# A change to a kernel

A Trainium2 kernel in Tile for eight cores. Each change is traced through the code before it is run; then its result is given, and at the end why.

## The inputs

From the reference program:

~~~python
kernel_name = 'mk_early_fusion_d1_tok_img256_7d6ab7'
~~~

The reference program's inputs, by name, type and shape, before any split over the cores:

~~~text
x: bfloat16 [4, 256, 64, 64]
txt: bfloat16 [4, 512, 256]
L0_tok_bases: bfloat16 [256, 3]
L0_tok_W_spline: bfloat16 [256, 768]
L0_tok_b_spline: bfloat16 [256]
L0_tok_W_base: bfloat16 [256, 256]
L0_tok_b_base: bfloat16 [256]
L0_attn_t: bfloat16 [4]
L0_attn_w_qkv: bfloat16 [256, 384]
L0_attn_mem_kv: bfloat16 [2, 4, 32, 4]
L0_attn_w_out: bfloat16 [128, 256]
L0_attn_b_out: bfloat16 [256]
L0_attn_g_out: bfloat16 [256]
L0_attn_g_pre: bfloat16 [256]
L0_ffn_W_ih: bfloat16 [1024, 256]
L0_ffn_W_hh: bfloat16 [1024, 256]
L0_ffn_b_ih: bfloat16 [1024]
L0_ffn_b_hh: bfloat16 [1024]
L0_ffn_W_lin: bfloat16 [2, 256]
L0_ffn_b_lin: bfloat16 [2]
L0_ffn_fw_att: bfloat16 [1, 256]
L0_ffn_bw_att: bfloat16 [1, 256]
~~~

## The kernel

This version passes the check below. Lines that stand in the diff are not repeated here, as marked.

~~~python
import numpy as np
import concourse.bass as bass
import concourse.tile as tile
from concourse import mybir
from concourse.kernels.custom_comms.mesh import tile_mesh_allgather_device
BF = mybir.dt.bfloat16
F32 = mybir.dt.float32
AF = mybir.ActivationFunctionType
OP = mybir.AluOpType
AX = mybir.AxisListType
GROUPS = [list(range(8))]
NT = 19
# ... lines 13 to 18 stand in the diff
def kernel(tc, ins, outs):
    nc = tc.nc
    out = outs[0]
    V, S, G, PE, SY = nc.vector, nc.scalar, nc.gpsimd, nc.tensor, nc.sync
# ... lines 23 to 34 stand in the diff
    mask_np = np.zeros((2, 128, 2), dtype=np.float32)
    mask_np[1, :, 0] = 1.0
    mask_np[0, :, 1] = 1.0
    mask_d = nc.inline_tensor(mask_np, name="k_mask")
    ident = T([128, 128], name="ident")
    bas_b = T([128, 2, 3], name="bas_b")
    wsp = T([128, 2, 768], name="wsp")
    wba = T([128, 2, 256], name="wba")
    S.dma_start(out=bas_b[:], in_=ins["L0_tok_bases"].rearrange("(t p) k -> p t k", p=128))
    S.dma_start(out=ident[:], in_=ident_d[:, :])
    S.dma_start(out=wsp[:], in_=ins["L0_tok_W_spline"].rearrange("(t p) k -> p t k", p=128))
    S.dma_start(out=wba[:], in_=ins["L0_tok_W_base"].rearrange("(t p) k -> p t k", p=128))
    pid = SY.partition_id()
    half = pid % 2
    x = ins["x"][0].rearrange("c h w -> c (h w)").rearrange("(t p) n -> p t n", p=128)
    xr = T([128, 2, 2080], name="xr")
    SY.dma_start(out=xr[:, 0, 32:2080], in_=x[:, 0, bass.ds(half * 2048, 2048)])
    SY.dma_start(out=xr[:, :, 0:32], in_=x[:, :, bass.ds((1 - half) * 2048 + 2016, 32)])
    SY.dma_start(out=xr[:, 1, 32:2080], in_=x[:, 1, bass.ds(half * 2048, 2048)])
    tbias = T([2, 256], name="tbias")
    G.dma_start(out=tbias[0:1, :], in_=ins["L0_tok_b_spline"][None, :])
    G.dma_start(out=tbias[1:2, :], in_=ins["L0_tok_b_base"][None, :])
    wqkv_n = T([128, 2, 384], name="wqkv_n")
    G.dma_start(out=wqkv_n[:], in_=ins["L0_attn_w_qkv"].rearrange("(t p) k -> p t k", p=128))
    gpre = T([128, 2], name="gpre")
    G.dma_start(out=gpre[:], in_=ins["L0_attn_g_pre"].rearrange("(t p) -> p t", p=128))
    htx = T([128, 2, 256], name="htx")
    txt = ins["txt"][0]
    SY.dma_start(out=htx[:], in_=txt[bass.ds(half * 256, 256), :].rearrange("(u p) e -> p u e", p=128))
    hx = T([64, 256], name="hx")
    SY.dma_start(out=hx[32:64, :], in_=txt[224:256, :])
    memk = T([128, 4], name="memk")
    SY.dma_start(out=memk[:], in_=ins["L0_attn_mem_kv"][0].rearrange("h d n -> (h d) n"))
    memv = T([128, 4], name="memv")
    SY.dma_start(out=memv[:], in_=ins["L0_attn_mem_kv"][1].rearrange("h d n -> (h d) n"))
    mask = T([128, 2], F32, name="mask")
    SY.dma_start(out=mask[:], in_=mask_d[bass.ds(half, 1), :, :].rearrange("o p k -> (o p) k"))
    wout = T([128, 256], name="wout")
    SY.dma_start(out=wout[:], in_=ins["L0_attn_w_out"][:, :])
    gout = T([128, 256], name="gout")
    SY.dma_start(out=gout[:], in_=ins["L0_attn_g_out"][:].partition_broadcast(128))
    bout = T([128, 256], name="bout")
    SY.dma_start(out=bout[:], in_=ins["L0_attn_b_out"][:].partition_broadcast(128))
    wih_n = T([128, 8, 256], name="wih_n")
    SY.dma_start(out=wih_n[:], in_=ins["L0_ffn_W_ih"].rearrange("(t p) k -> p t k", p=128))
    whh_n = T([128, 8, 256], name="whh_n")
    SY.dma_start(out=whh_n[:], in_=ins["L0_ffn_W_hh"].rearrange("(t p) k -> p t k", p=128))
    bihh = T([128, 2, 8], name="bihh")
    SY.dma_start(out=bihh[:, 0, :], in_=ins["L0_ffn_b_ih"].rearrange("(t p) -> p t", p=128))
    SY.dma_start(out=bihh[:, 1, :], in_=ins["L0_ffn_b_hh"].rearrange("(t p) -> p t", p=128))
    wl = T([128, 2, 2], name="wl")
    for l in range(2):
        SY.dma_start(out=wl[:, l, :], in_=ins["L0_ffn_W_lin"][l].rearrange("(t p) -> p t", p=128))
    bl = T([128, 2], name="bl")
    SY.dma_start(out=bl[:], in_=ins["L0_ffn_b_lin"][:].partition_broadcast(128))
    att = T([128, 2, 2], name="att")
    SY.dma_start(out=att[:, 0, :], in_=ins["L0_ffn_fw_att"][0].rearrange("(t p) -> p t", p=128))
    SY.dma_start(out=att[:, 1, :], in_=ins["L0_ffn_bw_att"][0].rearrange("(t p) -> p t", p=128))
    bas = T([128, 2, 3], F32, name="bas")
    V.tensor_copy(out=bas[:], in_=bas_b[:])
    ones2 = T([2, 128], name="ones2")
    V.memset(ones2[:], 1.0)
    onec = T([128, 1], name="onec")
    V.memset(onec[:], 1.0)
    nhalf = T([128, 8], F32, name="nhalf")
    G.memset(nhalf[:], -0.5)
    psx = ExitStack()
    ps = psx.enter_context(tc.psum_pool(name="ps", bufs=1))
    def P(tag, shape, bufs, dt=F32):
        return ps.tile(shape, dt, name=tag, tag=tag, bufs=bufs)
    wt = T([128, 8, 256], name="wt")
    for q in range(4):
        pt = P("pt", [128, 2, 256], 2, BF)
        for i in range(2):
            kk = q * 2 + i
            k, ct = kk // 2, kk % 2
            for et in range(2):
                if k < 3:
                    src = wsp[:, et, ct * 384:(ct + 1) * 384].rearrange("p (c k) -> p k c", k=3)[:, k, :]
                else:
                    src = wba[:, et, ct * 128:(ct + 1) * 128]
                PE.transpose(pt[:, i, et * 128:(et + 1) * 128], src, ident[:])
        V.tensor_copy(out=wt[:, q * 2:(q + 1) * 2, :], in_=pt[:])
    wr = T([128, 2, 384], name="wr")
    gpre32 = T([128, 2], F32, name="gpre32")
    V.tensor_copy(out=gpre32[:], in_=gpre[:])
    for ct in range(2):
        V.tensor_scalar(wr[:, ct, 0:128], wqkv_n[:, ct, 0:128], gpre32[:, ct:ct + 1], None, OP.mult)
        V.tensor_scalar(wr[:, ct, 128:256], wqkv_n[:, ct, 256:384], gpre32[:, ct:ct + 1], None, OP.mult)
        V.tensor_scalar(wr[:, ct, 256:384], wqkv_n[:, ct, 128:256], gpre32[:, ct:ct + 1], None, OP.mult)
    sg = T([128, 8, 16, 130], name="sg")
    sgb = T([128, 2, 4, 130], name="sgb")
# ... lines 127 to 132 stand in the diff
    kmx = T([128, 10], F32, name="kmx")
    qT = T([128, NT * 128], name="qT")
    vv = T([128, NT, 128], name="vv")
    wk = pre.enter_context(tc.sbuf_pool(name="wk", bufs=4))
    def rows(t):
        return 64 if t == 18 else 128
    def ln_pair(tiles, hsrc):
        n = len(tiles)
        t0 = tiles[0]
        r = rows(t0)
        for i, t in enumerate(tiles):
            st = wk.tile([128, 6], F32, name="st", bufs=8)
            V.bn_stats(out=st[:r, :], in_=hsrc[i])
            V.bn_aggr(out=mv[:r, t, :], in_=st[:r, :])
        tmp = wk.tile([128, 2, 2], F32, name="tmp")
        V.tensor_scalar(tmp[:r, 0, 0:n], mv[:r, t0:t0 + n, 1], 1e-5, None, OP.add)
        V.tensor_scalar(tmp[:r, 1, 0:n], mv[:r, t0:t0 + n, 1], 1e-30, None, OP.max)
        pw = wk.tile([128, 2, 2], F32, name="pw")
# ... lines 151 to 190 stand in the diff
        V.tensor_reduce(out=qsum[:r, 0:4 * n], in_=eq[:r, 0:n].rearrange("p i h d -> p (i h) d"), axis=AX.X, op=OP.add)
        qrec = wk.tile([128, 8], F32, name="qrec")
        V.reciprocal(qrec[:r, 0:4 * n], qsum[:r, 0:4 * n])
# ... lines 194 to 204 stand in the diff
            PE.matmul(dst, lhs(kk), wt[:, kk, :], start=kk == 0, stop=False)
        PE.matmul(dst, ones2[:, 0:r], tbias[:], start=False, stop=True)
    def bases(g):
        for ct in range(2):
            for k in range(3):
# ... lines 210 to 234 stand in the diff
    V.tensor_reduce(out=m3[:, 2:3], in_=memk[:], axis=AX.X, op=OP.max)
    V.tensor_scalar(nm3[:, 0:1], m3[:, 2:3], -1.0, None, OP.mult)
    ekm = T([128, 4], name="ekm")
    S.activation(ekm[:], memk[:], AF.Exp, bias=nm3[:, 0:1])
    V.tensor_reduce(out=s3[:, 2:3], in_=ekm[:], axis=AX.X, op=OP.add)
    mt = P("pt", [4, 2, 128], 2, BF)
    PE.transpose(mt[:, 0, :], ekm[:], ident[:])
    PE.transpose(mt[:, 1, :], memv[:], ident[:])
    mts = T([4, 2, 128], name="mts")
    V.tensor_copy(out=mts[:], in_=mt[:])
    cm = P("kp", [128, 128], 1)
    PE.matmul(cm[:], mts[:, 1, :], mts[:, 0, :], start=True, stop=True)
    bd = T([128, 3, 128], name="bd")
    V.memset(bd[:], 0.0)
    for h in range(4):
        sl = slice(32 * h, 32 * h + 32)
        V.tensor_copy(out=bd[sl, 2, sl], in_=cm[sl, sl])
    gout16 = T([128, 256], F32, name="gout16")
    V.tensor_scalar(gout16[:], gout[:], 16.0, None, OP.mult)
    pay = T([128, 34], F32, name="pay")
    mneg = T([128, 1], name="mneg")
    V.tensor_reduce(out=mneg[:], in_=kmx[:, 0:9], axis=AX.X, op=OP.max, negate=True)
    V.tensor_scalar(pay[:, 32:33], mneg[:], -1.0, None, OP.mult)
    mrow_p = P("kp", [1, 128], 1)
    PE.matmul(mrow_p[:], mneg[:], ident[:], start=True, stop=True)
# ... lines 260 to 276 stand in the diff
        sl = slice(32 * h, 32 * h + 32)
        V.tensor_copy(out=pay[sl, 0:32], in_=cx[sl, sl])
# ... lines 279 to 284 stand in the diff
    wih_p = T([128, 8, 256], name="wih_p")
    w0c = T([128, 8], F32, name="w0c")
    V.tensor_copy(out=w0c[:], in_=wih_n[:, :, 0])
    for j in range(8):
        V.tensor_scalar(wih_p[:, j, :], wih_n[:, j, :], w0c[:, j:j + 1], 2.0 if j in (4, 5) else 1.0, OP.subtract, OP.mult)
    V.tensor_copy(out=wih_p[:, :, 0], in_=bsum[:])
    V.tensor_scalar(whh_n[:, 4:6, :], whh_n[:, 4:6, :], 2.0, None, OP.mult)
    wihT = T([128, 2, 1024], name="wihT")
    whhT = T([128, 2, 1024], name="whhT")
    for dst, src in ((wihT, wih_p), (whhT, whh_n)):
        for ct in range(2):
            for j in range(0, 8, 4):
                pt = P("pt", [128, 512], 2, BF)
                for i in range(4):
                    PE.transpose(pt[:, i * 128:(i + 1) * 128], src[:, j + i, ct * 128:(ct + 1) * 128], ident[:])
                S.copy(out=dst[:, ct, j * 128:(j + 4) * 128], in_=pt[:])
    wlr = T([128, 2, 2, 128], name="wlr")
    wl32 = T([128, 2, 2], F32, name="wl32")
    V.tensor_copy(out=wl32[:], in_=wl[:])
    for l in range(2):
        for ct in range(2):
            V.tensor_copy(out=wlr[:, l, ct, :], in_=wl[:, l, ct:ct + 1].to_broadcast([128, 128]))
    V.tensor_scalar(wlr[:, 0], wlr[:, 0], -1.0, None, OP.mult)
    thr = T([128, 1], F32, name="thr")
    V.tensor_tensor(thr[:], bl[:, 0:1], bl[:, 1:2], OP.subtract)
    att32 = T([128, 2, 2], F32, name="att32")
    V.tensor_copy(out=att32[:], in_=att[:])
    fmb = T([128, 2], F32, name="fmb")
    V.tensor_tensor(fmb[:], att32[:, 0, :], att32[:, 1, :], OP.subtract)
    dg = T([128, 3, 2, 128], name="dg")
    nbw = T([128, 2], F32, name="nbw")
    V.tensor_scalar(nbw[:], att32[:, 1, :], -1.0, None, OP.mult)
    for ct in range(2):
        V.tensor_scalar(dg[:, 0, ct, :], ident[:], 2.0, None, OP.mult)
        V.tensor_scalar(dg[:, 1, ct, :], ident[:], att32[:, 0, ct:ct + 1], None, OP.mult)
        V.tensor_scalar(dg[:, 2, ct, :], ident[:], nbw[:, ct:ct + 1], None, OP.mult)
    pidv = V.partition_id()
    pr2 = T([128, 2, 34], F32, name="pr2")
    V.tensor_copy(out=pr2[:], in_=ev1[:, bass.ds((pidv // 2) * 2, 2), :])
    V.tensor_copy(out=m3[:, 0:2], in_=pr2[:, :, 32])
    V.tensor_copy(out=s3[:, 0:2], in_=pr2[:, :, 33])
    V.tensor_reduce(out=nm3[:, 1:2], in_=m3[:], axis=AX.X, op=OP.max, negate=True)
    a3 = T([128, 3], F32, name="a3")
    S.activation(a3[:], m3[:], AF.Exp, bias=nm3[:, 1:2])
    t3 = T([128, 3], F32, name="t3")
    V.tensor_tensor(t3[:], a3[:], s3[:], OP.mult)
    ssum = T([128, 2], F32, name="ssum")
    V.tensor_reduce(out=ssum[:, 0:1], in_=t3[:], axis=AX.X, op=OP.add)
    V.reciprocal(ssum[:, 1:2], ssum[:, 0:1])
    coef = T([128, 3], F32, name="coef")
    V.tensor_scalar(coef[:], a3[:], ssum[:, 1:2], 32.0 ** -0.5, OP.mult, OP.mult)
    for h in range(4):
        sl = slice(32 * h, 32 * h + 32)
        V.tensor_copy(out=bd[sl, 0:2, sl], in_=pr2[sl, :, 0:32])
    mp = [P(tg, [128, 256], 2) for tg in ("hp", "qv", "hp")]
    for i in range(3):
        PE.matmul(mp[i][:], bd[:, i, :], wout[:], start=True, stop=True)
    ma = T([128, 256], F32, name="ma")
    V.tensor_scalar(ma[:], mp[2][:], coef[:, 2:3], None, OP.mult)
    V.scalar_tensor_tensor(ma[:], bout[:], 0.25, ma[:], OP.mult, OP.add)
    V.scalar_tensor_tensor(ma[:], mp[0][:], coef[:, 0:1], ma[:], OP.mult, OP.add)
    mcat = T([128, 512], name="mcat")
# ... lines 347 to 458 stand in the diff
        if k >= WARM:
            hn = Hs[:, s, :, a:b]
        elif k == WARM - 1:
# ... lines 462 to 475 stand in the diff
                PE.matmul(dl[:], wlr[:, l, ct, :], Hs[:, s, ct, :], start=n == 0, stop=n == 3)
                n += 1
# ... lines 478 to 497 stand in the diff
    V.memset(oneb[:], 1.0)
# ... lines 499 to 557 stand in the diff
~~~

## The check

Each version is built for the chip and then run in the instruction-level simulator with its race detector on. The run must end, and the outputs must be finite and agree with the reference within bounds. A version can fail by a data race, a semaphore race, a deadlock, NaN or inf, wrong values, a read of memory that it has not written, or a refusal by the build. The simulator fills memory that was never written with NaN and refuses most reads of bytes that still belong to an earlier tile. Tile gives a tile its slot at its first write; tiles of one tag take their slots in the order in which the code first writes them, while other ready work may be reordered; a deadlock over slots is found when the kernel is built.

## Change 1, to the kernel above

~~~diff
--- before.py
+++ after.py
@@ -13,6 +13,7 @@
 NC = 146
 L = 16
 WARM = 24
+GATE = (0, 1, 4, 5, 2, 3, 6, 7)
 def input_shard_spec():
     b = ("core_a", "core_b")
     return {"x": (b, None, None, None), "txt": (b, None, None)}
@@ -23,12 +24,17 @@
     from contextlib import ExitStack
     es = ExitStack()
     cst = es.enter_context(tc.sbuf_pool(name="cst", bufs=1))
+    gw = es.enter_context(tc.sbuf_pool(name="gw", bufs=2))
+    prc_x = ExitStack()
+    prc = prc_x.enter_context(tc.sbuf_pool(name="prc", bufs=1))
     pre = ExitStack()
     prp = pre.enter_context(tc.sbuf_pool(name="prp", bufs=1))
-    TMP = {"xr", "wsp", "wba", "wqkv_n", "htx", "hx", "wih_n", "whh_n", "wt", "sg", "sgb", "hy", "xnT", "qT", "vv", "ek", "sgh",
-           "wih_p", "gout", "gout16", "bd", "wr", "mcat", "ma", "bout", "wout", "hb"}
+    TMP = {"xr", "wsp", "wba", "wqkv_n", "htx", "hx", "wih_n", "whh_n", "wt", "sg", "sgb", "xnT", "vv", "ek", "sgh",
+           "wih_p", "gout", "gout16", "bd", "wr", "ma", "bout", "wout", "hb"}
+    TMC = {"hy", "qT", "mcat", "n2", "mv2"}
     def T(shape, dt=BF, name=None):
-        return (prp if name in TMP else cst).tile(shape, dt, name=name)
+        pool = prp if name in TMP else prc if name in TMC or name.startswith("x3_") else cst
+        return pool.tile(shape, dt, name=name)
     import ml_dtypes
     ident_np = np.eye(128, dtype=np.float32)
     ident_d = nc.inline_tensor(ident_np.astype(ml_dtypes.bfloat16), name="k_ident")
@@ -127,6 +133,7 @@
     xv = xr[:].rearrange("p t (c s) -> p t s c", s=16)
     mv = T([128, NT + 1, 2], F32, name="mv")
     V.memset(mv[:], 1.0)
+    rstd = T([128, NT + 1], F32, name="rstd")
     hb = T([128, NT, 256], name="hb")
     hy = T([128, NT, 256], name="hy")
     xnT = T([128, 2, NT * 128], name="xnT")
@@ -151,40 +158,34 @@
         G.tensor_tensor(pw[:r, :, 0:n], tmp[:r, :, 0:n], nhalf[:r, 0:4].rearrange("p (a b) -> p a b", b=2)[:, :, 0:n], OP.pow)
         s2 = wk.tile([128, 2], F32, name="s2")
         V.scalar_tensor_tensor(s2[:r, 0:n], pw[:r, 0, 0:n], 1.6e13, pw[:r, 1, 0:n], OP.mult, OP.min)
-        hs = wk.tile([128, 2, 2], F32, name="hs")
-        G.tensor_scalar(hs[:r, 0, 0:n], pw[:r, 0, 0:n], 1.0, None, OP.add)
-        G.tensor_tensor(hs[:r, 1, 0:n], mv[:r, t0:t0 + n, 0], pw[:r, 0, 0:n], OP.mult)
+        G.tensor_copy(out=rstd[:r, t0:t0 + n], in_=pw[:r, 0, 0:n])
         pt = P("pt", [128, 2, 2, 128], 2, BF)
         for i, t in enumerate(tiles):
             xn = wk.tile([128, 256], BF, name="xn", bufs=4)
             V.tensor_scalar(xn[:r, :], hsrc[i], mv[:r, t, 0:1], s2[:r, i:i + 1], OP.subtract, OP.mult)
             for ct in range(2):
                 PE.transpose(pt[:, ct, i, 0:r], xn[:r, ct * 128:(ct + 1) * 128], ident[:r, :r])
-        for i, t in enumerate(tiles):
-            G.tensor_scalar(hy[:r, t, :], hsrc[i], hs[:r, 0, i:i + 1], hs[:r, 1, i:i + 1], OP.mult, OP.subtract)
         w = r * n
         S.copy(out=xnT[:, :, t0 * 128:t0 * 128 + w], in_=pt[:].rearrange("p t i c -> p t (i c)")[:, :, 0:w])
-    def qkv_pair(g, tiles):
+    def kmax_pair(g, t0):
+        kp = P("kp", [128, 256], 1)
+        for ct in range(2):
+            PE.matmul(kp[:], wr[:, ct, 256:384], xnT[:, ct, t0 * 128:t0 * 128 + 256], start=ct == 0, stop=ct == 1)
+        V.tensor_reduce(out=kmx[:, g:g + 1], in_=kp[:], axis=AX.X, op=OP.max)
+    def q_pair(tiles):
         t0 = tiles[0]
         n = len(tiles)
         r = rows(t0)
-        if t0 != 18:
-            kp = P("kp", [128, 256], 1)
-            for ct in range(2):
-                PE.matmul(kp[:], wr[:, ct, 256:384], xnT[:, ct, t0 * 128:t0 * 128 + 256], start=ct == 0, stop=ct == 1)
-            V.tensor_reduce(out=kmx[:, g:g + 1], in_=kp[:], axis=AX.X, op=OP.max)
-        qv = P("qv", [128, 2, 256], 2)
+        qv = P("qv", [128, 2, 128], 2)
         for i, t in enumerate(tiles):
             for ct in range(2):
-                PE.matmul(qv[:r, i, :], xnT[:, ct, t * 128:t * 128 + r], wr[:, ct, 0:256], start=ct == 0, stop=ct == 1)
+                PE.matmul(qv[:r, i, :], xnT[:, ct, t * 128:t * 128 + r], wr[:, ct, 0:128], start=ct == 0, stop=ct == 1)
         qm = wk.tile([128, 8], F32, name="qm")
-        qsrc = qv[:r, 0:n, 0:128].rearrange("p i (h d) -> p i h d", d=32)
+        qsrc = qv[:r, 0:n, :].rearrange("p i (h d) -> p i h d", d=32)
         V.tensor_reduce(out=qm[:r, 0:4 * n].rearrange("p (i h) -> p i h", h=4), in_=qsrc, axis=AX.X, op=OP.max)
         qs = wk.tile([128, 2, 4, 32], BF, name="qs")
         V.tensor_tensor(qs[:r, 0:n], qsrc,
                         qm[:r, 0:4 * n].rearrange("p (i h) -> p i h", h=4).unsqueeze(3).to_broadcast([r, n, 4, 32]), OP.subtract)
-        if t0 != 18:
-            S.copy(out=vv[:, t0:t0 + n, :], in_=qv[:, 0:n, 128:256])
         eq = wk.tile([128, 2, 4, 32], BF, name="eq")
         S.activation(eq[:r, 0:n], qs[:r, 0:n], AF.Exp)
         qsum = wk.tile([128, 8], F32, name="qsum")
@@ -194,11 +195,20 @@
         qn = wk.tile([128, 2, 128], BF, name="qn")
         G.tensor_tensor(qn[:r, 0:n].rearrange("p i (h d) -> p (i h) d", d=32), eq[:r, 0:n].rearrange("p i h d -> p (i h) d"),
                         qrec[:r, 0:4 * n].unsqueeze(2).to_broadcast([r, 4 * n, 32]), OP.mult)
-        qtp = P("qtp", [128, 256], 1, BF)
+        qtp = P("kp", [128, 256], 1, BF)
         for i, t in enumerate(tiles):
             PE.transpose(qtp[:, i * 128:i * 128 + r], qn[:r, i, :], ident[:r, :r])
         w = r * n
         V.tensor_copy(out=qT[:, t0 * 128:t0 * 128 + w], in_=qtp[:, 0:w])
+    def hy_pair(tiles, hsrc):
+        t0 = tiles[0]
+        n = len(tiles)
+        r = rows(t0)
+        hs = wk.tile([128, 2, 2], F32, name="hs")
+        V.tensor_scalar(hs[:r, 0, 0:n], rstd[:r, t0:t0 + n], 1.0, None, OP.add)
+        V.scalar_tensor_tensor(hs[:r, 1, 0:n], mv[:r, t0:t0 + n, 0], -1.0, rstd[:r, t0:t0 + n], OP.mult, OP.mult)
+        for i, t in enumerate(tiles):
+            S.activation(hy[:r, t, :], hsrc[i], AF.Identity, bias=hs[:r, 1, i:i + 1], scale=hs[:r, 0, i:i + 1])
     def tok_tile(dst, lhs):
         r = dst.shape[0]
         for kk in range(8):
@@ -210,25 +220,20 @@
                 S.activation(sg[:, k * 2 + ct, 4 * g:4 * g + 4, :], xv[:, ct, 4 * g:4 * g + 4, :], AF.Sigmoid, scale=bas[:, ct, k:k + 1])
             S.activation(sgb[:, ct], xv[:, ct, 4 * g:4 * g + 4, :], AF.Sigmoid)
             V.tensor_tensor(sg[:, 6 + ct, 4 * g:4 * g + 4, :], sgb[:, ct], xv[:, ct, 4 * g:4 * g + 4, :], OP.mult)
+    hrc = {t: hb[:, t, :] for t in range(16)}
+    hrc.update({16: htx[:, 0, :], 17: htx[:, 1, :], 18: hx[:, :]})
+    ln_pair([16, 17], [hrc[16], hrc[17]])
+    kmax_pair(8, 16)
     for g in range(4):
         bases(g)
-    for pr in range(8):
-        t0 = 2 * pr
-        hp = P("hp", [128, 2, 256], 2)
-        for i in range(2):
-            tok_tile(hp[:, i, :], lambda kk: sg[:, kk, t0 + i, 2:130])
-        S.copy(out=hb[:, t0:t0 + 2, :], in_=hp[:])
-        ln_pair([t0, t0 + 1], [hb[:, t0, :], hb[:, t0 + 1, :]])
-        qkv_pair(pr, [t0, t0 + 1])
-    hp = P("hp", [128, 2, 256], 2)
-    sgh = T([128, 8, 32], name="sgh")
-    G.tensor_copy(out=sgh[:].rearrange("p k (j s) -> p k s j", j=2), in_=sg[:, :, :, 0:2])
-    tok_tile(hp[0:32, 0, :], lambda kk: sgh[:, kk, :])
-    V.tensor_copy(out=hx[0:32, :], in_=hp[0:32, 0, :])
-    ln_pair([16, 17], [htx[:, 0, :], htx[:, 1, :]])
-    qkv_pair(8, [16, 17])
-    ln_pair([18], [hx[:, :]])
-    qkv_pair(9, [18])
+        for pr in (2 * g, 2 * g + 1):
+            t0 = 2 * pr
+            hp = P("hp", [128, 2, 256], 2)
+            for i in range(2):
+                tok_tile(hp[:, i, :], lambda kk: sg[:, kk, t0 + i, 2:130])
+            V.tensor_copy(out=hb[:, t0:t0 + 2, :], in_=hp[:])
+            ln_pair([t0, t0 + 1], [hb[:, t0, :], hb[:, t0 + 1, :]])
+            kmax_pair(pr, t0)
     m3 = T([128, 3], F32, name="m3")
     s3 = T([128, 3], F32, name="s3")
     nm3 = T([128, 2], F32, name="nm3")
@@ -260,17 +265,19 @@
     mrow = T([1, 128], name="mrow")
     V.tensor_copy(out=mrow[:], in_=mrow_p[:])
     ek = T([128, 18, 128], name="ek")
-    cx = P("qtp", [128, 130], 1)
-    for g in range(5):
-        tiles = range(4 * g, min(4 * g + 4, 18))
-        n = len(tiles)
-        kp = P("qv" if g % 2 else "hp", [128, 4, 128], 2)
-        for i, t in enumerate(tiles):
-            for ct in range(2):
-                PE.matmul(kp[:, i, :], xnT[:, ct, t * 128:(t + 1) * 128], wr[:, ct, 256:384], start=ct == 0, stop=False)
-            PE.matmul(kp[:, i, :], ones2[0:1, :], mrow[:], start=False, stop=True)
-        S.activation(ek[:, 4 * g:4 * g + n, :], kp[:, 0:n, :], AF.Exp)
-        for t in tiles:
+    cx = P("cx", [128, 130], 1)
+    for pr in range(9):
+        t0 = 2 * pr
+        kv = P(("hp", "qv")[pr % 2], [128, 2, 256], 2)
+        for i in range(2):
+            t = t0 + i
+            for ct in range(2):
+                PE.matmul(kv[:, i, :], xnT[:, ct, t * 128:(t + 1) * 128], wr[:, ct, 128:384],
+                          start=i == 0 and ct == 0, stop=False, skip_group_check=True)
+            PE.matmul(kv[:, i, 128:256], ones2[0:1, :], mrow[:], start=False, stop=i == 1, skip_group_check=True)
+        S.activation(ek[:, t0:t0 + 2, :], kv[:, :, 128:256], AF.Exp)
+        V.tensor_copy(out=vv[:, t0:t0 + 2, :], in_=kv[:, :, 0:128])
+        for t in (t0, t0 + 1):
             PE.matmul(cx[:, 0:128], vv[:, t, :], ek[:, t, :], start=t == 0, stop=t == 17, skip_group_check=True)
             PE.matmul(cx[:, 128:129], ek[:, t, :], onec[:], start=False, stop=t == 17, skip_group_check=True)
     for h in range(4):
@@ -279,6 +286,16 @@
     V.tensor_copy(out=pay[:, 33:34], in_=cx[:, 128:129])
     ev1 = T([128, 8, 34], F32, name="ev1")
     tile_mesh_allgather_device(tc, ev1[:], pay[:], "R p f -> S p R f", replica_groups=GROUPS)
+    hp = P("hp", [128, 2, 256], 2)
+    sgh = T([128, 8, 32], name="sgh")
+    G.tensor_copy(out=sgh[:].rearrange("p k (j s) -> p k s j", j=2), in_=sg[:, :, :, 0:2])
+    tok_tile(hp[0:32, 0, :], lambda kk: sgh[:, kk, :])
+    V.tensor_copy(out=hx[0:32, :], in_=hp[0:32, 0, :])
+    ln_pair([18], [hx[:, :]])
+    CORD = [[16, 17], [18], [8, 9], [10, 11], [12, 13], [14, 15], [0, 1], [2, 3], [4, 5], [6, 7]]
+    for tiles in CORD:
+        q_pair(tiles)
+        hy_pair(tiles, [hrc[t] for t in tiles])
     bsum = T([128, 8], F32, name="bsum")
     V.tensor_tensor(bsum[:], bihh[:, 0, :], bihh[:, 1, :], OP.add)
     V.tensor_scalar(bsum[:, 4:6], bsum[:, 4:6], 2.0, None, OP.mult)
@@ -347,112 +364,110 @@
     V.scalar_tensor_tensor(mcat[:, 0:256], mp[1][:], coef[:, 1:2], ma[:], OP.mult, OP.add)
     V.tensor_tensor(mcat[:, 256:512], mcat[:, 0:256], gout16[:], OP.mult)
     h2 = T([128, NT, 256], name="h2")
-    x3T = T([128, 2, 16, 148], name="x3T")
+    x3T = T([128, 16, 2, 148], name="x3T")
     n2 = T([128, 20], F32, name="n2")
-    V.memset(n2[:], 1.0)
     x3s = [T([128, 256], name=f"x3_{i}") for i in range(6)]
     for i in range(6):
         V.memset(x3s[i][:, 0:1], 1.0)
     xi = [0]
     mv2 = T([128, NT + 1, 2], F32, name="mv2")
-    V.memset(mv2[:], 1.0)
-    OTAG = ["hp", "qv", "hp", "qv", "kp"]
-    oi = 0
-    for tiles in [[16, 17], [18], [8, 9], [10, 11], [12, 13], [14, 15], [0, 1], [2, 3], [4, 5], [6, 7]]:
+    psx.close()
+    pre.close()
+    wc = prc_x.enter_context(tc.sbuf_pool(name="wc", bufs=4))
+    lpx = ExitStack()
+    lp = lpx.enter_context(tc.psum_pool(name="lp", bufs=1))
+    def c_pair(tiles):
         n = len(tiles)
         t0 = tiles[0]
         r = rows(t0)
         ops = []
         for t in tiles:
-            tg = ("hp", "qv")[oi % 2]
-            oi += 1
-            op_ = P(tg, [128, 512], 2)
+            op_ = lp.tile([128, 512], F32, name="co", bufs=2)
             PE.matmul(op_[:r, :], qT[:, t * 128:t * 128 + r], mcat[:], start=True, stop=True)
-            jk = wk.tile([128, 256], BF, name="jk")
+            jk = wc.tile([128, 256], BF, name="jk")
             S.activation(jk[:r, :], op_[:r, 0:256], AF.Square, accum_out=n2[:r, t:t + 1])
             ops.append(op_)
-        so = wk.tile([128, 2, 2], F32, name="so")
+        so = wc.tile([128, 2, 2], F32, name="so")
         V.tensor_scalar(so[:r, 0, 0:n], n2[:r, t0:t0 + n], 1e-24, None, OP.max)
         G.tensor_tensor(so[:r, 1, 0:n], so[:r, 0, 0:n], nhalf[:r, 0:n], OP.pow)
         for i, t in enumerate(tiles):
             V.scalar_tensor_tensor(h2[:r, t, :], ops[i][:r, 256:512], so[:r, 1, i:i + 1], hy[:r, t, :], OP.mult, OP.add)
-            st = wk.tile([128, 6], F32, name="st", bufs=8)
+            st = wc.tile([128, 6], F32, name="st", bufs=8)
             V.bn_stats(out=st[:r, :], in_=h2[:r, t, :])
             V.bn_aggr(out=mv2[:r, t, :], in_=st[:r, :])
-        rs = wk.tile([128, 2, 2], F32, name="rs")
+        rs = wc.tile([128, 2, 2], F32, name="rs")
         V.tensor_scalar(rs[:r, 0, 0:n], mv2[:r, t0:t0 + n, 1], 1e-5, None, OP.add)
         G.tensor_tensor(rs[:r, 1, 0:n], rs[:r, 0, 0:n], nhalf[:r, 0:n], OP.pow)
-        pt = P("pt", [128, 2, 2, 128], 2, BF)
+        pt = lp.tile([128, 2, 2, 128], BF, name="ct", bufs=1)
         for i, t in enumerate(tiles):
             x3 = x3s[xi[0] % 6]
             xi[0] += 1
             V.tensor_scalar(x3[:r, 1:256], h2[:r, t, 1:256], mv2[:r, t, 0:1], rs[:r, 1, i:i + 1], OP.subtract, OP.mult)
             for ct in range(2):
-                PE.transpose(pt[:, ct, i, 0:r], x3[:r, ct * 128:(ct + 1) * 128], ident[:r, :r])
+                PE.transpose(pt[:, i, ct, 0:r], x3[:r, ct * 128:(ct + 1) * 128], ident[:r, :r])
         if t0 < 16:
-            S.copy(out=x3T[:, :, t0:t0 + 2, 2:130], in_=pt[:])
+            S.copy(out=x3T[:, t0:t0 + 2, :, 2:130], in_=pt[:])
         elif t0 == 16:
-            for ct in range(2):
-                S.copy(out=x3T[:, ct, :, 132:148].rearrange("p s c -> p c s"), in_=pt[:, ct].rearrange("p u (c s) -> p (u c) s", s=16))
+            for u in range(2):
+                for ct in range(2):
+                    (S.copy if ct else V.tensor_copy)(out=x3T[:, :, ct, 132 + 8 * u:140 + 8 * u],
+                                                      in_=pt[:, u, ct, :].rearrange("p (c s) -> p s c", s=16))
         else:
             for ct in range(2):
-                im = pt[:, ct, 0, 0:32].rearrange("p (j s) -> p s j", j=2)
-                tx = pt[:, ct, 0, 32:64].rearrange("p (j s) -> p s j", j=2)
-                V.tensor_copy(out=x3T[:, ct, :, 0:2], in_=im)
-                hsel = wk.tile([128, 16, 2], F32, name="hsel")
+                im = pt[:, 0, ct, 0:32].rearrange("p (j s) -> p s j", j=2)
+                tx = pt[:, 0, ct, 32:64].rearrange("p (j s) -> p s j", j=2)
+                V.tensor_copy(out=x3T[:, :, ct, 0:2], in_=im)
+                hsel = wc.tile([128, 16, 2], F32, name="hsel")
                 V.tensor_scalar(hsel[:], im, mask[:, 1:2], None, OP.mult)
-                V.scalar_tensor_tensor(x3T[:, ct, :, 130:132], tx, mask[:, 0:1], hsel[:], OP.mult, OP.add)
-    psx.close()
-    pre.close()
-    evp = es.enter_context(tc.sbuf_pool(name="evp", bufs=1))
+                V.scalar_tensor_tensor(x3T[:, :, ct, 130:132], tx, mask[:, 0:1], hsel[:], OP.mult, OP.add)
     Hs = T([128, 16, 2, NC], name="Hs")
     Ss = T([128, 17, 2, NC], name="Ss")
     G.memset(Ss[:, 0], 0.0)
     h0s = T([128, 2, NC], name="h0s")
     c0s = T([128, 2, NC], F32, name="c0s")
-    lpx = ExitStack()
-    lp = lpx.enter_context(tc.psum_pool(name="lp", bufs=1))
-    dlp = lpx.enter_context(tc.psum_pool(name="dlp", bufs=2))
-    gw = lpx.enter_context(tc.sbuf_pool(name="gw", bufs=2))
+    c1s = T([128, 2, NC], F32, name="c1s")
     gcols = [(0, 73), (73, 146)]
     gp = [lp.tile([128, 2, 512], F32, name=f"gp{g}") for g in range(2)]
     steps = [(2, s) for s in range(8, 16)] + [(1, s) for s in range(16)] + [(0, s) for s in range(16)]
     steps = steps[len(steps) - WARM - 16:]
     hprev = [None, None]
     cprev = [None, None]
+    def gdst(g, n, w):
+        return gp[g][:, 0, n * w:(n + 1) * w] if n < 6 else gp[g][:, 1, (n - 6) * w:(n - 5) * w]
     def xpart(k, g):
         d, s = steps[k]
         a, b = gcols[g]
-        w = b - a
-        for j in range(8):
-            dst = gp[g][:, j // 4, (j % 4) * w:(j % 4 + 1) * w]
-            for ct in range(2):
-                PE.matmul(dst, wihT[:, ct, j * 128:(j + 1) * 128], x3T[:, ct, s, 2 - d + a:2 - d + b],
-                          start=(j % 4 == 0 and ct == 0), stop=(k == 0 and ct == 1), skip_group_check=True)
+        for n, j in enumerate(GATE):
+            for ct in range(2):
+                PE.matmul(gdst(g, n, b - a), wihT[:, ct, j * 128:(j + 1) * 128], x3T[:, s, ct, 2 - d + a:2 - d + b],
+                          start=(n in (0, 6) and ct == 0), stop=(k == 0 and ct == 1), skip_group_check=True)
     def hpart(k, g):
         a, b = gcols[g]
-        w = b - a
-        for j in range(8):
-            dst = gp[g][:, j // 4, (j % 4) * w:(j % 4 + 1) * w]
-            for ct in range(2):
-                PE.matmul(dst, whhT[:, ct, j * 128:(j + 1) * 128], hprev[g][:, ct, :], start=False, stop=ct == 1, skip_group_check=True)
+        for n, j in enumerate(GATE):
+            for ct in range(2):
+                PE.matmul(gdst(g, n, b - a), whhT[:, ct, j * 128:(j + 1) * 128], hprev[g][:, ct, :],
+                          start=False, stop=ct == 1, skip_group_check=True)
     def cell(k, g):
         d, s = steps[k]
         a, b = gcols[g]
         w = b - a
-        sgt = gw.tile([128, 8, w], BF, name=f"sgt{g}")
-        S.activation(sgt[:].rearrange("p (b j) c -> p b (j c)", b=2), gp[g][:, :, 0:4 * w], AF.Sigmoid)
-        t1 = gw.tile([128, 2, w], F32, name=f"t1{g}")
-        V.scalar_tensor_tensor(t1[:], sgt[:, 4:6, :], -0.5, sgt[:, 0:2, :], OP.add, OP.mult)
+        sgt = gw.tile([128, 6, w], BF, name=f"sgt{g}")
+        S.activation(sgt[:].rearrange("p j c -> p (j c)"), gp[g][:, 0, 0:6 * w], AF.Sigmoid)
+        sgo = gw.tile([128, 2, w], BF, name=f"sgo{g}")
+        S.activation(sgo[:].rearrange("p j c -> p (j c)"), gp[g][:, 1, 0:2 * w], AF.Sigmoid)
+        t1 = gw.tile([128, 2, w], BF, name=f"t1{g}")
+        V.scalar_tensor_tensor(t1[:], sgt[:, 2:4, :], -0.5, sgt[:, 0:2, :], OP.add, OP.mult)
         if k == WARM - 1:
             c = c0s[:, :, a:b]
+        elif k == WARM + 15:
+            c = c1s[:, :, a:b]
         else:
             c = gw.tile([128, 2, w], F32, name=f"c{g}")[:]
         if cprev[g] is None:
             V.tensor_copy(out=c, in_=t1[:])
         else:
             t2 = gw.tile([128, 2, w], F32, name=f"t2{g}")
-            V.tensor_tensor(t2[:], sgt[:, 2:4, :], cprev[g], OP.mult)
+            V.tensor_tensor(t2[:], sgt[:, 4:6, :], cprev[g], OP.mult)
             V.tensor_tensor(c, t1[:], t2[:], OP.add)
         th = gw.tile([128, 2, w], BF, name=f"th{g}")
         S.activation(th[:], c, AF.Tanh, scale=2.0)
@@ -462,14 +477,14 @@
             hn = h0s[:, :, a:b]
         else:
             hn = gw.tile([128, 2, w], BF, name=f"h{g}")[:]
-        V.tensor_tensor(hn, sgt[:, 6:8, :], th[:], OP.mult)
+        V.tensor_tensor(hn, sgo[:], th[:], OP.mult)
         if k == WARM - 1 and g == 0:
             V.tensor_scalar(h0s[:, :, 0:1], h0s[:, :, 0:1], mask[:, 0:1], None, OP.mult)
             V.tensor_scalar(c0s[:, :, 0:1], c0s[:, :, 0:1], mask[:, 0:1], None, OP.mult)
         hprev[g] = hn
         cprev[g] = c
     def account(s):
-        dl = dlp.tile([128, NC], F32, name="dl")
+        dl = lp.tile([128, NC], F32, name="ct", bufs=1)
         n = 0
         for l in range(2):
             for ct in range(2):
@@ -478,20 +493,57 @@
         w = gw.tile([128, 2, NC], BF, name="w")
         V.scalar_tensor_tensor(w[:], dl[:].unsqueeze(1).to_broadcast([128, 2, NC]), thr[:, 0:1], Hs[:, s], OP.is_gt, OP.mult)
         G.tensor_tensor(Ss[:, s + 1], Ss[:, s], w[:], OP.add)
+    op = T([128, 18, 256], name="op")
+    def partial(t, a, extra=None):
+        ob = lp.tile([128, 256], F32, name="co", bufs=2)
+        for ct in range(2):
+            dst = ob[:, ct * 128:(ct + 1) * 128]
+            for i in range(3):
+                PE.matmul(dst, a[ct][i], dg[:, i, ct, :], start=ct == 0 and i == 0, stop=False, skip_group_check=True)
+            if extra is not None:
+                PE.matmul(dst, extra[ct], ident[:], start=False, stop=False, skip_group_check=True)
+        V.tensor_tensor(op[:, t, :], ob[:], h2[:, t, :], OP.add)
+    def img_partial(t):
+        partial(t, [[Hs[:, t, ct, 0:128], Ss[:, t, ct, 0:128], Ss[:, t + 1, ct, 0:128]] for ct in range(2)])
     K = len(steps)
+    order = CORD[2:]
+    for tiles in CORD[:4]:
+        c_pair(tiles)
     for g in range(2):
         xpart(0, g)
-    for k in range(K):
+    for k in range(WARM):
+        if k % 2 == 0 and k // 2 + 2 < len(order):
+            c_pair(order[k // 2 + 2])
         for g in range(2):
             if k:
                 hpart(k, g)
             cell(k, g)
+            xpart(k + 1, g)
+    prc_x.close()
+    evp = es.enter_context(tc.sbuf_pool(name="evp", bufs=1))
+    evo = evp.tile([128, 8, 18 * 256], BF, name="evo")
+    ev2 = T([128, 8, 260], F32, name="ev2")
+    pay2 = T([128, 260], F32, name="pay2")
+    cc_x = ExitStack()
+    cc = cc_x.enter_context(tc.collective(replica_groups=GROUPS, shared_outs=[evo[:], ev2[:]], sems=6))
+    incs = {}
+    def send(q, dst, src):
+        incs[q] = (cc.remote_dma_broadcast_einops(dst, src, remote_sem=cc.sems[q], repeat="R p f -> S p R f"), dst)
+    def send_tiles(q, a, b):
+        send(q, evo[:, :, a * 256:b * 256], op[:, a:b, :].rearrange("p t e -> p (t e)"))
+    for k in range(WARM, K):
+        for g in range(2):
+            hpart(k, g)
+            cell(k, g)
             if k + 1 < K:
                 xpart(k + 1, g)
         if k > WARM:
-            account(steps[k - 1][1])
+            s = steps[k - 1][1]
+            account(s)
+            img_partial(s)
+            if s % 4 == 3:
+                send_tiles(s // 4, s - 3, s + 1)
     account(15)
-    lpx.close()
     ce = T([128, 2, 2, 129], F32, name="ce")
     V.memset(ce[:, :, :, 0:1], 0.0)
     oneb = T([128, 128], name="oneb")
@@ -499,59 +551,57 @@
     for ct in range(2):
         V.tensor_tensor_scan(ce[:, ct, 0, 1:129], oneb[:], Ss[:, 16, ct, 0:128], 0.0, OP.mult, OP.add)
         V.tensor_tensor_scan(ce[:, ct, 1, 1:17], oneb[:, 0:16], Ss[:, 16, ct, 130:146], 0.0, OP.mult, OP.add)
-    pay2 = T([128, 4], F32, name="pay2")
-    V.tensor_copy(out=pay2[:, 0:2], in_=ce[:, :, 0, 128])
-    V.tensor_copy(out=pay2[:, 2:4], in_=ce[:, :, 1, 16])
-    ev2 = T([128, 8, 4], F32, name="ev2")
-    tile_mesh_allgather_device(tc, ev2[:], pay2[:], "R p f -> S p R f", replica_groups=GROUPS)
-    p2 = T([128, 2, 2, 2], F32, name="p2")
-    V.tensor_copy(out=p2[:].rearrange("p a b c -> p a (b c)"), in_=ev2[:, bass.ds((pidv // 2) * 2, 2), :])
-    isum = T([128, 2], F32, name="isum")
-    V.tensor_tensor(isum[:], p2[:, 0, 0, :], p2[:, 1, 0, :], OP.add)
-    car = T([128, 2, 2], F32, name="car")
-    V.tensor_scalar(car[:, 0, :], p2[:, 0, 0, :], mask[:, 0:1], None, OP.mult)
-    V.scalar_tensor_tensor(car[:, 1, :], p2[:, 0, 1, :], mask[:, 0:1], isum[:], OP.mult, OP.add)
-    tot = T([128, 2], F32, name="tot")
-    V.tensor_tensor(tot[:], p2[:, 0, 1, :], p2[:, 1, 1, :], OP.add)
-    V.tensor_tensor(tot[:], tot[:], isum[:], OP.add)
-    V.tensor_tensor(tot[:], tot[:], att32[:, 1, :], OP.mult)
-    ks = T([128, 2, 2], F32, name="ks")
-    for sgm in range(2):
-        V.tensor_tensor(ks[:, sgm, :], car[:, sgm, :], fmb[:], OP.mult)
-        V.tensor_tensor(ks[:, sgm, :], ks[:, sgm, :], tot[:], OP.add)
-    kc = T([128, 2, 128], name="kc")
+        V.tensor_scalar(pay2[:, ct * 128:(ct + 1) * 128], ce[:, ct, 0, 0:128], fmb[:, ct:ct + 1], None, OP.mult)
+    V.tensor_copy(out=pay2[:, 256:258], in_=ce[:, :, 0, 128])
+    V.tensor_copy(out=pay2[:, 258:260], in_=ce[:, :, 1, 16])
+    send(5, ev2[:], pay2[:])
+    img_partial(15)
+    send_tiles(3, 12, 16)
     kx = T([128, 2, 16, 16], name="kx")
-    for ct in range(2):
-        V.tensor_scalar(kc[:, ct, :], ce[:, ct, 0, 0:128], fmb[:, ct:ct + 1], ks[:, 0, ct:ct + 1], OP.mult, OP.add)
-        V.tensor_scalar(kx[:, ct], ce[:, ct, 1, 0:16].unsqueeze(2).to_broadcast([128, 16, 16]), fmb[:, ct:ct + 1], ks[:, 1, ct:ct + 1], OP.mult, OP.add)
-    po = es.enter_context(tc.psum_pool(name="po", bufs=4))
-    op = T([128, 18, 256], name="op")
     htt = T([128, 3, 2, 256], name="htt")
     for ct in range(2):
+        V.tensor_scalar(kx[:, ct], ce[:, ct, 1, 0:16].unsqueeze(2).to_broadcast([128, 16, 16]), fmb[:, ct:ct + 1], None, OP.mult)
         for i, src in enumerate((Hs[:, :, ct, 130:146], Ss[:, 0:16, ct, 130:146], Ss[:, 1:17, ct, 130:146])):
-            G.tensor_copy(out=htt[:, i, ct, :].rearrange("p (c s) -> p c s", s=16), in_=src.rearrange("p s c -> p c s"))
-    for t in range(18):
-        ob = po.tile([128, 256], F32, name="ob")
-        PE.matmul(ob[:], ident[:], h2[:, t, :], start=True, stop=False, skip_group_check=True)
-        for ct in range(2):
-            dst = ob[:, ct * 128:(ct + 1) * 128]
-            if t < 16:
-                a = [Hs[:, t, ct, 0:128], Ss[:, t, ct, 0:128], Ss[:, t + 1, ct, 0:128]]
-                kk = kc[:, ct, :]
-            else:
-                u = t - 16
-                a = [htt[:, i, ct, 128 * u:128 * u + 128] for i in range(3)]
-                kk = kx[:, ct, u * 8:u * 8 + 8, :].rearrange("p c s -> p (c s)")
-            for i in range(3):
-                PE.matmul(dst, a[i], dg[:, i, ct, :], start=False, stop=False, skip_group_check=True)
-            PE.matmul(dst, kk, ident[:], start=False, stop=True, skip_group_check=True)
-        (V.tensor_copy if t % 2 else S.copy)(out=op[:, t, :], in_=ob[:])
-    evo = evp.tile([128, 8, 18 * 256], BF, name="evo")
-    tile_mesh_allgather_device(tc, evo[:], op[:].rearrange("p t e -> p (t e)"), "R p f -> S p R f", replica_groups=GROUPS)
+            S.copy(out=htt[:, i, ct, :].rearrange("p (c s) -> p c s", s=16), in_=src.rearrange("p s c -> p c s"))
+    for u in range(2):
+        partial(16 + u, [[htt[:, i, ct, 128 * u:128 * u + 128] for i in range(3)] for ct in range(2)],
+                [kx[:, ct, u * 8:u * 8 + 8, :].rearrange("p c s -> p (c s)") for ct in range(2)])
+    send_tiles(4, 16, 18)
+    for q in (5, 0, 1, 2, 3, 4):
+        cc.wait_inc(cc.sems[q], incs[q][0], acquire=[incs[q][1]])
+    cc_x.close()
+    lpx.close()
+    po = es.enter_context(tc.psum_pool(name="po", bufs=4))
+    tt = ev2[:, :, 256:260].rearrange("p (b h) (g t) -> p b h g t", h=2, g=2)
+    car = T([128, 4, 2, 2, 2], F32, name="car")
+    tot = T([128, 4, 2], F32, name="tot")
+    V.memset(car[:, :, 0, 0, :], 0.0)
+    V.tensor_copy(out=car[:, :, 1, 0, :], in_=tt[:, :, 0, 0, :])
+    V.tensor_tensor(car[:, :, 0, 1, :], tt[:, :, 0, 0, :], tt[:, :, 1, 0, :], OP.add)
+    V.tensor_tensor(car[:, :, 1, 1, :], car[:, :, 0, 1, :], tt[:, :, 0, 1, :], OP.add)
+    V.tensor_tensor(tot[:], car[:, :, 1, 1, :], tt[:, :, 1, 1, :], OP.add)
+    V.tensor_tensor(tot[:], tot[:], att32[:, 1, :].unsqueeze(1).to_broadcast([128, 4, 2]), OP.mult)
+    carf = car[:].rearrange("p b h g t -> p (b h g) t")
+    V.tensor_tensor(carf, carf, fmb[:].unsqueeze(1).to_broadcast([128, 16, 2]), OP.mult)
+    carb = car[:].rearrange("p b h g t -> p b (h g) t")
+    V.tensor_tensor(carb, carb, tot[:].unsqueeze(2).to_broadcast([128, 4, 4, 2]), OP.add)
+    ksr = car[:].rearrange("p b h g t -> p (b h) g t")
+    kb = T([128, 8, 2, 2, 128], name="kb")
+    kT = T([128, 8, 512], name="kT")
     for r in range(8):
+        V.tensor_tensor(kb[:, r, 0], ev2[:, r, 0:256].rearrange("p (t c) -> p t c", t=2),
+                        ksr[:, r, 0, :].unsqueeze(2).to_broadcast([128, 2, 128]), OP.add)
+        V.tensor_copy(out=kb[:, r, 1], in_=ksr[:, r, 1, :].unsqueeze(2).to_broadcast([128, 2, 128]))
+        kp2 = po.tile([128, 512], F32, name="kp2")
+        for i in range(4):
+            PE.matmul(kp2[:, i * 128:(i + 1) * 128], kb[:, r, i // 2, i % 2, :], ident[:], start=True, stop=True)
+        S.copy(out=kT[:, r, :], in_=kp2[:])
         b, hf = r // 2, r % 2
-        eng = SY if r % 2 else S
-        eng.dma_start(out=out[b, hf * 2048:(hf + 1) * 2048, :].rearrange("(c s) e -> c (s e)", s=16), in_=evo[:, r, 0:4096])
-        eng.dma_start(out=out[b, 4096 + hf * 256:4096 + (hf + 1) * 256, :].rearrange("(u p) e -> p u e", p=128),
-                      in_=evo[:, r, 4096:4608].rearrange("p (u e) -> p u e", u=2))
+        iv = evo[:, r, 0:4096].rearrange("p (s e) -> p s e", s=16)
+        tv = evo[:, r, 4096:4608].rearrange("p (u e) -> p u e", u=2)
+        E = G if r in (5, 7) else V
+        E.tensor_tensor(iv, iv, kT[:, r, 0:256].unsqueeze(1).to_broadcast([128, 16, 256]), OP.add)
+        E.tensor_tensor(tv, tv, kT[:, r, 256:512].unsqueeze(1).to_broadcast([128, 2, 256]), OP.add)
+        SY.dma_start(out=out[b, hf * 2048:(hf + 1) * 2048, :].rearrange("(c s) e -> c (s e)", s=16), in_=evo[:, r, 0:4096])
+        S.dma_start(out=out[b, 4096 + hf * 256:4096 + (hf + 1) * 256, :].rearrange("(u p) e -> p u e", p=128), in_=tv)
     es.close()
~~~

### Trace

1. Hunks in diff order.
   - `GATE` added.
   - Pools: `gw` moves to `es`, a new `prc` sits under `prp`, and `prc` takes the names in `TMC` (hy, qT, mcat, n2, mv2) and x3_*.
   - `rstd` is a new tile.
   - `ln_pair` stores `rstd`. `qkv_pair` splits into `kmax_pair` and `q_pair`, the hy work of `ln_pair` becomes `hy_pair`, and tag qtp becomes kp.
   - `bases` is interleaved with the token tiles.
   - The k/v pass uses `kv` in hp/qv, and `cx` gets its own tag.
   - Halo tile 18 and all q/hy work follow the first gather.
   - `c_pair` uses `lp` tags co and ct, and x3T becomes [128,16,2,148].
   - The LSTM gets reordered gates, `sgo` and `c1s`.
   - The output becomes `partial`, six sends on `cc.sems`, and a final add of kT.

2. PSUM banks of `ps`: pt 2, kp 1, hp 2, qv 2, cx 1 = 8. `lp`, opened after `psx.close()`: co 2, ct 1, gp0 2, gp1 2 = 7. `po` opens after `lpx.close()` with 4. All fit in eight. The widest tile, `kv` [128,2,256] F32, is 2048 bytes, one bank.

3. Are the accumulation bits right in `kv`? Only `start=i == 0 and ct == 0` clears the bank. For i=1 the first matmul lands on columns 256:512 with clear bits and overwrites; ct=1 adds. `mrow` adds on columns 128:256 of each i, the k half, because `wr[:, ct, 256:384]` holds wqkv columns 128:256. `ek` reads 128:256 and `vv` reads 0:128. That agrees with the old split.

4. `partial` has no matmul with stop set. The Trainium skill's PSUM page states that the last-matmul flag has no observable effect. The ct=1 half starts without start on bits cleared by ct=0, i=0, so it overwrites. The sum is finished before `V.tensor_tensor(op[:, t, :], ob[:], h2[:, t, :], OP.add)` through the tile dependency.

5. Token loop. g=0: `bases(0)` fills s 0..3; pr 0,1 read sg s 0..3. g=2: s 8..11, pr 4,5. g=3: s 12..15, pr 6,7. `ln_pair([16, 17])` runs first on `htx`, loaded by DMA, and fills kmx column 8; pairs fill 0..7. `kmx[:, 0:9]` is fully written. Tile 18 comes later and was never in the maximum.

6. Is `hy` the same? Old: x·(1+rstd) − mean·rstd. New bias: mean·(−1)·rstd, scale rstd+1, under Identity. Equal. `rstd[:r, t0:t0+n]` is written by `ln_pair` for each tile, with r=64 for 18. `hb` sits in `prp` and is last read before `pre.close()`.

7. Removed memsets of n2 and mv2: could unwritten rows be read? Reads are `n2[:r, t0:t0 + n]` and `mv2[:r, t, ...]`, the ranges that accum_out and bn_aggr wrote. For tile 18 both stop at row 64. Nothing outside is read.

8. x3T columns: 2:130 from image pairs, 132:148 as two blocks of eight, 0:2 and 130:132 from tile 18. `pt[:, u, ct, :]` as (c s) gives [16,8], matching the destination. Every column is written.

9. Does `xpart` outrun `c_pair`? WARM+16 = 40 steps, no trimming. Before the loop: text, 18, [8,9], [10,11]. k=0 makes [12,13], k=2 [14,15], k=4 [0,1], k=10 [6,7]. `xpart(4)` (s=12) is issued at k=3, `xpart(8)` (s=0) at k=7, `xpart(14)` (s=6) at k=13. Each source is written earlier in code.

10. Gates: n 0,1 = i, 2,3 = j 4,5 = g, 4,5 = j 2,3 = f, 6,7 = o. `t1` uses 2:4 with −0.5, `t2` uses 4:6 and h uses `sgo`. 6·73 = 438 columns fit a bank, and start falls at n=0 and n=6, one per bank. State chain: `c1s` only replaces the last c. At k=23 the masks on h0s and c0s column 0 precede `hpart(24, 0)`.

11. Sends: s=3, 7, 11 use sems 0, 1, 2 inside the loop; 5, 3, 4 follow. The six indices match `sems=6`, one semaphore per slice. `account(s)` writes Ss s+1 before `img_partial(s)` reads it, and op slices are written once, so no send source is overwritten. Could a fast peer write evo while this core still uses the old `prc` bytes? `shared_outs=[evo[:], ev2[:]]` declares both targets; the collective's handshake code is not printed. Reads follow `cc.wait_inc(..., acquire=[...])` for all six.

12. Final correction. tt splits 256:258 image and 258:260 text. car: h0 image 0, h1 image = first half, h0 text = image sum, h1 text = that plus the first text half. This matches the removed mask formulas; tot gains the second text half, times att32[1]. kT columns 0:256 are image by ct and 256:512 text, whose position-dependent part came through `kx`. The Pool adds for r 5 and 7 touch SBUF only.

13. Space. Summing every tile in bytes, padded to 32: cst about 98,400, gw 14,800, prc 18,900, prp 102,600, wk about 10,000, together near 245,000 against about 213,000 usable. That would overflow if all of cst were reserved while `prp` is open. The late tiles (Hs, Ss, op, ev2, htt, kb, kT) are first written after `pre.close()`, and slots come at first write. Counted that way, the first phase is near 35,000 + 18,900 + 102,600 + 10,000 ≈ 168,000, and the end, with evo's 73,728, is about 187,000. How the builder sizes a long-lived pool is not in the printed lines, so this is a risk rather than a finding.

14. Weighing. Indices, bits, gate order and tile order all close. The riskiest new access is the peers' writes into evo, on bytes formerly in `prc`, declared in `shared_outs` and closed for readers by `cc.wait_inc`. The remaining doubt is a refusal for space. The forecast is that the version passes, with refusal by the build as the main alternative.

Verdict before the run: it passes the check (chance of passing: 62 in 100).

### Result

The version was refused by the build.

~~~text
ValueError: Not enough space for pool "prp" with 100.15625 kb per partition, max_allocated=0 in MemoryType.SB. There was 78.84375 kb per partition left
Pool allocated at kernel.py:38
~~~

## Trying a fix

The message says that "prp" needs 100.15625 kb per partition while 78.84375 kb is left, so it is short by 21.3125 kb. The pool `wk` opens above it and adds 9.125 kb by its printed tiles, which makes 30.4375 kb to free. `cst`, `gw` and `prc` are charged in full when `prp` opens: a first write after `pre.close()` does not take a tile out of the `cst` total. That is where step 13's doubt goes the wrong way. The change lets `T` put the new `kb`, `kT` and larger `ev2` into `cst`, and adds `gw` and `prc` below `prp`. A repair can take end-only tiles out of `cst`. `evp` opens after `prc_x.close()`, before any of them is written, and it lives to the end, so it suits them all.

~~~diff
--- before.py
+++ after.py
@@ -33,6 +33,7 @@
            "wih_p", "gout", "gout16", "bd", "wr", "ma", "bout", "wout", "hb"}
     TMC = {"hy", "qT", "mcat", "n2", "mv2"}
+    TME = {"op", "ev2", "pay2", "ce", "oneb", "kx", "htt", "car", "tot", "kb", "kT"}
     def T(shape, dt=BF, name=None):
-        pool = prp if name in TMP else prc if name in TMC or name.startswith("x3_") else cst
+        pool = prp if name in TMP else prc if name in TMC or name.startswith("x3_") else evp if name in TME else cst
         return pool.tile(shape, dt, name=name)
     import ml_dtypes
@@ -494,5 +495,4 @@
         V.scalar_tensor_tensor(w[:], dl[:].unsqueeze(1).to_broadcast([128, 2, NC]), thr[:, 0:1], Hs[:, s], OP.is_gt, OP.mult)
         G.tensor_tensor(Ss[:, s + 1], Ss[:, s], w[:], OP.add)
-    op = T([128, 18, 256], name="op")
     def partial(t, a, extra=None):
         ob = lp.tile([128, 256], F32, name="co", bufs=2)
@@ -523,4 +523,5 @@
     evp = es.enter_context(tc.sbuf_pool(name="evp", bufs=1))
     evo = evp.tile([128, 8, 18 * 256], BF, name="evo")
+    op = T([128, 18, 256], name="op")
     ev2 = T([128, 8, 260], F32, name="ev2")
     pay2 = T([128, 260], F32, name="pay2")
~~~

The moved tiles take 41,568 bytes, or 40.59 kb, out of `cst`. After `prp` and `wk` about 10.1 kb stays free, and the end with a larger `evp` still totals near 187,000 bytes. `op` is now created before its first use by `partial`. The new risk is `ev2` on reused bytes, which `shared_outs` covers as it does for `evo`. Faults hidden by the refusal, in the six sends or the unstopped groups of `partial`, weigh more. Chance of passing: 72 in 100.

The patched version passed the check.

The run confirms that the pools now fit and that the whole patched version passes the check; it was not run on a chip. The patch cures the fault for the check by moving storage of eleven end-only tiles. No part of the change is given up. The run does not show how much room remains; `Hs` and `Ss` stay in `cst`.

## Why change 1 failed

A pool reserves room for all its tiles when it is placed, and every pool open beneath it keeps its whole reservation until it closes. The rule comes from the builder's space accounting, which the refusal and the passing run bear out. Before the change, `gw` opened only after `pre.close()`, while `kb`, `kT` and the large `ev2` did not exist, so `prp` found enough room. `prc` by itself adds nothing to the total, because its tiles came out of `prp` and `cst`.

On a chip. The build refuses this version, so no program exists and nothing reaches a chip.

The trace in hindsight. Step 13 reached the refusal and then let it go. Its total of 245,000 against 213,000 bytes pointed to the overflow, and its 102,600 for `prp` is within 40 bytes of what the builder asked for.

It then subtracted the late tiles because "slots come at first write". That rule says when a tile takes a slot inside its pool. It does not say that an open pool holds only slots already written. The resulting "168,000" was therefore false (its four printed terms add to 166,500 in any case, and they leave out the 14,800 of `gw`, which is open in that phase), and so was filing the overflow as "a risk rather than a finding".

The printed code gave a hint. `cst` opens first with `bufs=1`, has no close before `es.close()`, and takes every `T` name outside `TMP` and `TMC` that lacks the `x3_` prefix. The change opens `evp` only after `prc_x.close()`, a placement that is easy to explain if an open pool costs its full size.

Step 14 carried the error on: it kept the refusal only as "the main alternative" to a pass. Two smaller slips changed nothing. Step 2 calls `kv` the widest tile, which holds only within `ps`, since `gp0` and `gp1` are 4,096 bytes each. In step 5 it is `kmax_pair(8, 16)`, not `ln_pair`, that fills column 8 of `kmx`.

To carry over. When a change adds tiles to a long-lived pool or opens another pool beneath a large one, add the slots of all pools open at that moment (for each tag, its largest tile times `bufs`), including those of tiles written much later. First-write timing of slots does not reduce a pool's reservation.
